# A change to a kernel

A Trainium2 kernel in raw Bass. Each change is traced through the code before it is run; then its result is given, and at the end why.

## The reference

~~~python
import numpy as np
import jax
import jax.numpy as jnp
def _softmax(x, axis=-1):
    return jax.nn.softmax(x, axis=axis)
def _gelu(x):
    return jax.nn.gelu(x, approximate=True)
def _silu(x):
    return jax.nn.silu(x)
def _sigmoid(x):
    return jax.nn.sigmoid(x)
def _layernorm(x, axis=-1, eps=1e-05):
    m = jnp.mean(x, axis=axis, keepdims=True)
    v = jnp.var(x, axis=axis, keepdims=True)
    return (x - m) / jnp.sqrt(v + eps)
def _scatter_add(tgt, idx, src, axis=0):
    return tgt.at[idx].add(src)
def _segment_sum(src, seg, n):
    return jax.ops.segment_sum(src, seg, n)
kernel_name = 'mk_rec_standalone_d1_rec_r8_8dce69'
def setup_inputs(seed: int=0):
    np.random.seed(seed)
    _w = jnp.asarray
    def _rec_inputs():
        import jax
        import jax.numpy as jnp
        _rk = jax.random.key(seed)
        r_inputs = -0.000520686 + 1.00062 * jax.random.normal(jax.random.fold_in(_rk, 1), (512, 32, 32), jnp.float32)
        return r_inputs
    r_inputs = _rec_inputs()
    def _L0_rec_setup():
        import jax, jax.numpy as jnp
        import numpy as np
        B, N, K = (256, 32, 32)
        CIN_SIZE = [128, 128]
        key = jax.random.key(seed)
        k1, k2, k3 = jax.random.split(key, 3)
        inputs = jax.random.normal(k1, (B, N, K), dtype=jnp.float32)
        W0 = jax.random.normal(k2, (N * N, CIN_SIZE[0]), dtype=jnp.float32) * 0.04
        W1 = jax.random.normal(k3, (N * CIN_SIZE[0], CIN_SIZE[1]), dtype=jnp.float32) * 0.02
        return {'inputs': inputs, 'W0': W0, 'W1': W1}
    _L0_rec_all = _L0_rec_setup()
    _L0_rec_in = {k: v for k, v in _L0_rec_all.items() if k in ('W0', 'W1')}
    del _L0_rec_all
    return {'r_inputs': r_inputs, 'L0_rec_W0': _L0_rec_in['W0'], 'L0_rec_W1': _L0_rec_in['W1']}
def reference(r_inputs, L0_rec_W0, L0_rec_W1):
    import jax
    import jax.numpy as jnp
    def _L0_rec_ref(inputs, W0, W1):
        import jax, jax.numpy as jnp
        import numpy as np
        B, N, K = (256, 32, 32)
        CIN_SIZE = [128, 128]
        b, n, k = inputs.shape
        x = inputs
        res = []
        for W in (W0, W1):
            prev = x.shape[1]
            z = jnp.einsum('bhd,bmd->bhmd', inputs, x).reshape(b, n * prev, k)
            x = jnp.einsum('bpd,pj->bjd', z, W)
            res.append(x)
        out = jnp.sum(jnp.concatenate(res, axis=1), axis=-1)
        return out
    y = _L0_rec_ref(r_inputs, L0_rec_W0, L0_rec_W1)
    return y
_drawn_inputs = setup_inputs
def setup_inputs(seed=0):
    import zlib
    import numpy as np
    out = dict(_drawn_inputs(seed))
    spreads = {}
    factors = {}
    for name, (base, spread) in spreads.items():
        noise = np.random.default_rng([zlib.crc32(name.encode()), seed]).standard_normal(out[name].shape)
        drawn = base * np.exp(spread * noise) if base else spread * noise
        out[name] = jnp.asarray(drawn.astype(out[name].dtype))
    for name, factor in factors.items():
        out[name] = (out[name] * factor).astype(out[name].dtype)
    return out
~~~

## The kernel

This version passes the check below.

~~~python
from contextlib import ExitStack
import concourse.bass as bass
from concourse import mybir
F32 = mybir.dt.float32
F32R = mybir.dt.float32r
ALU = mybir.AluOpType
ACT = mybir.ActivationFunctionType
P = 128
BATCH, FIELDS, DIMS = 512, 32, 32
J = 128
LANES = P // FIELDS
GROUP_B = P // DIMS
STEP_GROUPS = 4
STEP_B = GROUP_B * STEP_GROUPS
STEP_COLS = STEP_B * DIMS
STEPS = BATCH // STEP_B
CHUNK_B = P
CHUNK_STEPS = CHUNK_B // STEP_B
CHUNKS = BATCH // CHUNK_B
PAIRS = CHUNK_STEPS // 2
VIEW_START = [0, 12, 1, 0]
VIEW_STEP = [0, 1, 2, 2]
VIEWS = len(VIEW_START)
TILE_VIEWS = [(0, 1), (0, 2), (0, 3), (1, 2)]
TILES = len(TILE_VIEWS)
DIAGONAL = 2
TABLE_ROWS = FIELDS + max(a + s * (LANES - 1) for a, s in zip(VIEW_START, VIEW_STEP))
SPLIT_TILES = 3
HALVES = 2
TERMS = 4
LAST_PAIRS = FIELDS // 2
LAST_ROWS = TERMS * LAST_PAIRS
LAST_COLS = STEP_COLS // HALVES
GCOLS = (FIELDS + 1) * GROUP_B
W1_LOADS = 4
def field_of(view, r, lane):
    return (r + VIEW_START[view] + lane * VIEW_STEP[view]) % FIELDS
def cin_kernel(nc, x_table, x_last, x_dims, w0_upper, w0_lower, w0_last, signs, w1, out):
    with ExitStack() as ctx:
        def sb(name, shape, dt=F32):
            return ctx.enter_context(nc.sbuf_tensor(name, shape, dt))
        def sem(name):
            return ctx.enter_context(nc.semaphore(name))
        views = [sb(f"views{p}", [P, VIEWS, STEP_COLS]) for p in range(2)]
        factors = [sb(f"factors{p}", [P, 2, LAST_COLS]) for p in range(2)]
        z = [sb(f"z{p}", [P, TILES, STEP_COLS]) for p in range(2)]
        z_high = [sb(f"z_high{p}", [P, SPLIT_TILES, STEP_COLS], F32R) for p in range(2)]
        z_low = [sb(f"z_low{p}", [P, SPLIT_TILES, STEP_COLS], F32R) for p in range(2)]
        z_last = [sb(f"z_last{p}", [P, LAST_COLS]) for p in range(2)]
        z_last_high = [sb(f"z_last_high{p}", [P, LAST_COLS], F32R) for p in range(2)]
        z_last_terms = [sb(f"z_last_terms{p}", [P, LAST_COLS], F32R) for p in range(2)]
        xblock = [sb(f"xblock{p}", [P, STEP_GROUPS, FIELDS + 1, GROUP_B]) for p in range(2)]
        x_by_dim = sb("x_by_dim", [P, STEPS, STEP_GROUPS, FIELDS])
        x1_sb = sb("x1_sb", [P, STEP_COLS])
        x1_turned = sb("x1_turned", [P, STEP_GROUPS, J])
        g_sb = sb("g_sb", [P, FIELDS + 1, CHUNK_B])
        out_sb = sb("out_sb", [P, 2 * J])
        w0_sb = sb("w0_sb", [P, TILES, J])
        w0_lower_sb = sb("w0_lower_sb", [P, TILES, J])
        w0_high = sb("w0_high", [P, SPLIT_TILES, J], F32R)
        w0_low = sb("w0_low", [P, SPLIT_TILES, J], F32R)
        w0_last_sb = sb("w0_last_sb", [P, 2, J])
        w0_last_sum = sb("w0_last_sum", [P, J])
        w0_last_high = sb("w0_last_high", [P, J], F32R)
        w0_last_terms = sb("w0_last_terms", [P, HALVES, J], F32R)
        signs_sb = sb("signs_sb", [P, 2])
        w1_sb = sb("w1_sb", [P, FIELDS, J])
        ident = sb("ident", [P, P])
        x1_ps = [ctx.enter_context(nc.psum_tensor(f"x1_ps{p}", [P, STEP_COLS], F32)) for p in range(2)]
        turned_ps = ctx.enter_context(nc.psum_tensor("turned_ps", [P, STEP_GROUPS, J], F32))
        g_ps = [ctx.enter_context(nc.psum_tensor(f"g_ps{k}", [P, 512], F32)) for k in range(2)]
        out_ps = ctx.enter_context(nc.psum_tensor("out_ps", [P, 512], F32))
        views_loaded = [[sem(f"view{v}_loaded{p}") for v in range(VIEWS)] for p in range(2)]
        factors_loaded = [sem(f"factors_loaded{p}") for p in range(2)]
        x_by_dim_begun = sem("x_by_dim_begun")
        x_by_dim_loaded = sem("x_by_dim_loaded")
        w0_loaded = sem("w0_loaded")
        w1_loaded = sem("w1_loaded")
        w0_cleared = sem("w0_cleared")
        w0_folded = sem("w0_folded")
        w0_highs = sem("w0_highs")
        w0_lows = sem("w0_lows")
        constants_made = sem("constants_made")
        z_made = sem("z_made")
        z_highs = sem("z_highs")
        z_lows = sem("z_lows")
        xblock_made = sem("xblock_made")
        z_whole_used = sem("z_whole_used")
        x1_done = sem("x1_done")
        x1_copied = sem("x1_copied")
        x1_was_turned = sem("x1_was_turned")
        turned_copied = sem("turned_copied")
        g_done = sem("g_done")
        g_copied = sem("g_copied")
        out_done = sem("out_done")
        out_copied = sem("out_copied")
        out_stored = sem("out_stored")
        sp_turns = sem("sp_turns")
        pool_turns = sem("pool_turns")
        Z_OPS = 4
        PARTS = 3
        CONSTANTS = 1 + 2 + 1 + 2 * GROUP_B
        W0_FILLS = 2
        W0_LOADS = 1 + 2 + (LANES - 1) + 2
        block = ctx.enter_context(nc.Block())
        @block.sync
        def _(sp):
            def load_view(v, column, p):
                rows = bass.AP(x_table.tensor, x_table.offset + VIEW_START[v] * BATCH * DIMS + column,
                               [[BATCH * DIMS, FIELDS], [VIEW_STEP[v] * BATCH * DIMS, LANES], [1, STEP_COLS]])
                sp.dma_start(views[p][:, v, :], rows).then_inc(views_loaded[p][v], 16)
            def load_factors(step, p):
                sp.dma_start(factors[p][:, :, :].rearrange("p k c -> p (k c)"), x_last[step, :, :])\
                    .then_inc(factors_loaded[p], 16)
            def load_pair(i):
                for p in range(2):
                    step = i * 2 + p
                    used = (step - 2) * Z_OPS
                    sp.wait_ge(z_made, used + 2).then_inc(sp_turns, 1)
                    for v in (0, 3):
                        load_view(v, step * STEP_COLS, p)
                    sp.wait_ge(z_made, used + 3).then_inc(sp_turns, 1)
                    for v in (1, 2):
                        load_view(v, step * STEP_COLS, p)
                    sp.wait_ge(z_made, used + 4).then_inc(sp_turns, 1)
                    load_factors(step, p)
            for p in range(2):
                for v in range(VIEWS):
                    load_view(v, p * STEP_COLS, p)
                load_factors(p, p)
                if p == 0:
                    sp.dma_start(x_by_dim[:, 0:CHUNK_STEPS, :, :].rearrange("p s g h -> p (s g h)"),
                                 x_dims[:, 0:CHUNK_STEPS * P]).then_inc(x_by_dim_begun, 16)
            load_pair(1)
            sp.dma_start(x_by_dim[:, CHUNK_STEPS:, :, :].rearrange("p s g h -> p (s g h)"),
                         x_dims[:, CHUNK_STEPS * P:]).then_inc(x_by_dim_loaded, 16)
            with sp.Fori(2, STEPS // 2) as i:
                load_pair(i)
        @block.gpsimd
        def _(pool):
            pool.memset(w0_lower_sb[:, DIAGONAL, :], 0.0).then_inc(w0_cleared, 1)
            pool.memset(w0_last_terms[:, :, :].bitcast(F32), 0.0).then_inc(w0_cleared, 1)
            pool.memset(ident[:, :], 0.0).then_inc(constants_made, 1)
            for p in range(2):
                pool.memset(xblock[p][:, :, :, :], 0.0).then_inc(constants_made, 1)
            pool.wait_ge(constants_made, 3)
            pool.affine_select(out=ident[:, :], in_=ident[:, :], compare_op=ALU.not_equal, fill=1.0,
                               base=0, pattern=[[-1, P]], channel_multiplier=1).then_inc(constants_made, 1)
            for p in range(2):
                for b in range(GROUP_B):
                    pool.wait_ge(constants_made, 4 + p * GROUP_B + b)
                    pool.memset(xblock[p][b * DIMS:(b + 1) * DIMS, :, FIELDS, b:b + 1], 1.0)\
                        .then_inc(constants_made, 1)
            def block_diagonal(step, p, first=False):
                if not first:
                    pool.wait_ge(g_done, (step - 1) * 2).then_inc(pool_turns, 1)
                for b in range(GROUP_B):
                    rows = slice(b * DIMS, (b + 1) * DIMS)
                    if not (first and p == 0 and b == 0):
                        pool.wait_ge(xblock_made, step * GROUP_B + b).then_inc(pool_turns, 1)
                    pool.tensor_copy(xblock[p][rows, :, 0:FIELDS, b], x_by_dim[rows, bass.ds(step, 1), :, :]
                                     .rearrange("p s g h -> p (s g) h")).then_inc(xblock_made, 1)
            pool.wait_ge(constants_made, CONSTANTS)
            pool.wait_ge(x_by_dim_begun, 16)
            for p in range(2):
                block_diagonal(p, p, first=True)
            with pool.Fori(1, PAIRS) as i:
                for p in range(2):
                    block_diagonal(i * 2 + p, p)
            pool.wait_ge(x_by_dim_loaded, 16)
            with pool.Fori(PAIRS, STEPS // 2) as i:
                for p in range(2):
                    block_diagonal(i * 2 + p, p)
        @block.vector
        def _(dve):
            def products(step, p, i, first):
                loaded = (i + 1) * 16
                for v in range(3):
                    dve.wait_ge(views_loaded[p][v], loaded)
                dve.tensor_tensor(z[p][:, 0:2, :], views[p][:, 0:1, :].broadcast_to([P, 2, STEP_COLS]),
                                  views[p][:, 1:3, :], ALU.mult).then_inc(z_made, 1)
                dve.wait_ge(views_loaded[p][3], loaded)
                dve.tensor_tensor(z[p][:, 2, :], views[p][:, 0, :], views[p][:, 3, :], ALU.mult).then_inc(z_made, 1)
                if not first:
                    dve.wait_ge(z_whole_used, step - 1)
                dve.tensor_tensor(z[p][:, 3, :], views[p][:, 1, :], views[p][:, 2, :], ALU.mult).then_inc(z_made, 1)
                dve.wait_ge(factors_loaded[p], loaded)
                dve.tensor_tensor(z_last[p][:, :], factors[p][:, 0, :], factors[p][:, 1, :], ALU.mult).then_inc(z_made, 1)
            def lows(step, p):
                for part, tiles in enumerate((slice(0, 2), slice(2, 3))):
                    dve.wait_ge(z_highs, step * PARTS + part + 1)
                    dve.tensor_tensor(z_low[p][:, tiles, :], z[p][:, tiles, :], z_high[p][:, tiles, :].bitcast(F32),
                                      ALU.subtract).then_inc(z_lows, 1)
                dve.wait_ge(z_highs, step * PARTS + PARTS)
                dve.scalar_tensor_tensor(out=z_last_terms[p][:, :], in0=z_last_high[p][:, :].bitcast(F32),
                                         scalar=signs_sb[:, 0:1], in1=z_last[p][:, :], op0=ALU.mult, op1=ALU.add)\
                    .then_inc(z_lows, 1)
            def fold_weights():
                dve.wait_ge(w0_loaded, 16 * W0_LOADS)
                dve.tensor_tensor(w0_sb[:, :, :], w0_sb[:, :, :], w0_lower_sb[:, :, :], ALU.add)\
                    .then_inc(w0_folded, 1)
                dve.tensor_tensor(w0_last_sum[:, :], w0_last_sb[:, 0, :], w0_last_sb[:, 1, :], ALU.add)\
                    .then_inc(w0_folded, 1)
            def weight_lows():
                dve.wait_ge(w0_highs, 2)
                dve.tensor_tensor(w0_low[:, :, :], w0_sb[:, 0:SPLIT_TILES, :], w0_high[:, :, :].bitcast(F32),
                                  ALU.subtract).then_inc(w0_lows, 1)
                dve.wait_ge(w0_cleared, W0_FILLS)
                for half in range(HALVES):
                    rows = slice(half * LAST_ROWS, (half + 1) * LAST_ROWS)
                    dve.scalar_tensor_tensor(out=w0_last_terms[rows, half, :], in0=w0_last_high[rows, :].bitcast(F32),
                                             scalar=signs_sb[rows, 1:2], in1=w0_last_sum[rows, :],
                                             op0=ALU.mult, op1=ALU.add).then_inc(w0_lows, 1)
            products(0, 0, 0, True)
            fold_weights()
            lows(0, 0)
            weight_lows()
            products(1, 1, 0, True)
            lows(1, 1)
            with dve.Fori(1, STEPS // 2) as i:
                for p in range(2):
                    products(i * 2 + p, p, i, False)
                    lows(i * 2 + p, p)
        @block.scalar
        def _(act):
            act.dma_start(w0_sb[:, :, :].rearrange("p t j -> p (t j)"), w0_upper).then_inc(w0_loaded, 16)
            for tiles in (slice(0, DIAGONAL), slice(DIAGONAL + 1, TILES)):
                act.dma_start(w0_lower_sb[:, tiles, :], w0_lower[:, tiles, :]).then_inc(w0_loaded, 16)
            act.dma_start(w0_last_sb[:, :, :], w0_last).then_inc(w0_loaded, 16)
            act.dma_start(signs_sb[:, :], signs).then_inc(w0_loaded, 16)
            act.wait_ge(w0_cleared, 1)
            for lane in range(1, LANES):
                act.dma_start(w0_lower_sb[lane:lane + (FIELDS - 1) * LANES + 1:LANES, DIAGONAL, :],
                              w0_lower[lane:lane + (FIELDS - 1) * LANES + 1:LANES, DIAGONAL, :])\
                    .then_inc(w0_loaded, 16)
            def highs(step, p, parts=range(PARTS)):
                for part in parts:
                    if part < PARTS - 1:
                        tiles = (slice(0, 2), slice(2, 3))[part]
                        act.wait_ge(z_made, step * Z_OPS + part + 1)
                        act.activation(z_high[p][:, tiles, :], z[p][:, tiles, :], ACT.Copy).then_inc(z_highs, 1)
                    else:
                        act.wait_ge(z_made, step * Z_OPS + Z_OPS)
                        act.activation(z_last_high[p][:, :], z_last[p][:, :], ACT.Copy).then_inc(z_highs, 1)
            def x1_copy(step, p):
                act.wait_ge(x1_done, step + 1)
                act.activation(x1_sb[:, :], x1_ps[p][:, :], ACT.Copy).then_inc(x1_copied, 1)
            def turned_copy(step):
                act.wait_ge(x1_was_turned, step + 1)
                act.activation(x1_turned[:, :, :], turned_ps[:, :, :], ACT.Copy).then_inc(turned_copied, 1)
            def g_copies(step, chunk_step):
                for k in range(2):
                    act.wait_ge(g_done, step * 2 + k + 1)
                    source = g_ps[k][:, 0:2 * GCOLS].rearrange("p (g h b) -> p h g b", g=2, b=GROUP_B)
                    target = g_sb[:, :, bass.ds(chunk_step * STEP_B + k * 2 * GROUP_B, 2 * GROUP_B)]
                    act.activation(target.rearrange("p h (g b) -> p h g b", g=2), source, ACT.Copy)\
                        .then_inc(g_copied, 1)
            def store(c, first=False):
                act.wait_ge(out_done, c + 1)
                if not first:
                    act.wait_ge(out_stored, c * 16)
                act.activation(out_sb[:, :], out_ps[:, 0:2 * J], ACT.Copy).then_inc(out_copied, 1)
                act.wait_ge(out_copied, c + 1)
                act.dma_start(out[bass.ds(c * CHUNK_B, CHUNK_B), :], out_sb[:, :]).then_inc(out_stored, 16)
            def turn(step, p, chunk_step, finished=None, first=False, last=False):
                if chunk_step is not None:
                    x1_copy(step - 1, 1 - p)
                if not last:
                    highs(step + 1, 1 - p, range(1))
                if chunk_step is not None:
                    turned_copy(step - 1)
                if not last:
                    highs(step + 1, 1 - p, range(1, PARTS))
                if finished is not None:
                    store(finished, first)
                if chunk_step is not None:
                    g_copies(step - 1, chunk_step)
            def chunk_start(c, first=False):
                turn(c * CHUNK_STEPS, 0, CHUNK_STEPS - 1)
                turn(c * CHUNK_STEPS + 1, 1, 0, finished=c - 1, first=first)
            def chunk_rest(c, pairs):
                with act.Fori(1, pairs) as i:
                    for p in range(2):
                        turn(c * CHUNK_STEPS + i * 2 + p, p, i * 2 + p - 1)
            highs(0, 0)
            act.wait_ge(w0_folded, 2)
            act.activation(w0_high[:, :, :], w0_sb[:, 0:SPLIT_TILES, :], ACT.Copy).then_inc(w0_highs, 1)
            act.activation(w0_last_high[:, :], w0_last_sum[:, :], ACT.Copy).then_inc(w0_highs, 1)
            for k in range(W1_LOADS):
                part = slice(k * FIELDS // W1_LOADS, (k + 1) * FIELDS // W1_LOADS)
                act.dma_start(w1_sb[:, part, :], w1[:, part, :]).then_inc(w1_loaded, 16)
            turn(0, 0, None)
            turn(1, 1, 0)
            chunk_rest(0, PAIRS)
            chunk_start(1, first=True)
            chunk_rest(1, PAIRS)
            with act.Fori(2, CHUNKS - 1) as c:
                chunk_start(c)
                chunk_rest(c, PAIRS)
            chunk_start(CHUNKS - 1)
            chunk_rest(CHUNKS - 1, PAIRS - 1)
            turn(STEPS - 2, 0, CHUNK_STEPS - 3)
            turn(STEPS - 1, 1, CHUNK_STEPS - 2, last=True)
            x1_copy(STEPS - 1, 1)
            turned_copy(STEPS - 1)
            g_copies(STEPS - 1, CHUNK_STEPS - 1)
            store(CHUNKS - 1)
            act.wait_ge(out_stored, 16 * CHUNKS)
        @block.tensor
        def _(pe):
            def split_tile(x1, p, t, start=False):
                pe.matmul(x1, w0_high[:, t, :], z_low[p][:, t, :], start=start, stop=False)
                pe.matmul(x1, w0_low[:, t, :], z_high[p][:, t, :], start=False, stop=False)
                pe.matmul(x1, w0_high[:, t, :], z_high[p][:, t, :], start=False, stop=False)
            def layer0_begin(step, p):
                pe.wait_ge(z_lows, step * PARTS + 1)
                split_tile(x1_ps[p][:, :], p, 0, start=True)
                pe.matmul(x1_ps[p][:, :], w0_sb[:, SPLIT_TILES, :], z[p][:, SPLIT_TILES, :], start=False, stop=False)\
                    .then_inc(z_whole_used, 1)
            def layer0_end(step, p):
                split_tile(x1_ps[p][:, :], p, 1)
                pe.wait_ge(z_lows, step * PARTS + PARTS)
                for t in range(2, SPLIT_TILES):
                    split_tile(x1_ps[p][:, :], p, t)
                for half in range(HALVES):
                    last = pe.matmul(x1_ps[p][:, half * LAST_COLS:(half + 1) * LAST_COLS], w0_last_terms[:, half, :],
                                     z_last_terms[p][:, :], start=False, stop=(half == HALVES - 1))
                last.then_inc(x1_done, 1)
            def turn_x1(step):
                pe.wait_ge(x1_copied, step + 1)
                for g in range(STEP_GROUPS):
                    last = pe.transpose(turned_ps[:, g, :], x1_sb[:, g * P:(g + 1) * P], ident[:, :])
                last.then_inc(x1_was_turned, 1)
            def layer1_gram(step, p, first):
                pe.wait_ge(xblock_made, (step + 1) * GROUP_B)
                pe.wait_ge(turned_copied, step + 1)
                for g in range(STEP_GROUPS):
                    if g % 2 == 0 and not first:
                        pe.wait_ge(g_copied, step * 2 - 1 + g // 2)
                    last = pe.matmul(g_ps[g // 2][:, (g % 2) * GCOLS:(g % 2 + 1) * GCOLS], x1_turned[:, g, :],
                                     xblock[p][:, g, :, :].rearrange("p h b -> p (h b)"), start=True, stop=True)
                    if g % 2 == 1:
                        last.then_inc(g_done, 1)
            def output(c, first=False):
                pe.wait_ge(g_copied, (c + 1) * (2 * CHUNK_STEPS))
                if first:
                    pe.wait_ge(w1_loaded, 16 * W1_LOADS)
                else:
                    pe.wait_ge(out_copied, c)
                pe.matmul(out_ps[:, 0:J], g_sb[:, FIELDS, :], ident[:, :], start=True, stop=True)
                for h in range(FIELDS):
                    last = pe.matmul(out_ps[:, J:2 * J], g_sb[:, h, :], w1_sb[:, h, :],
                                     start=(h == 0), stop=(h == FIELDS - 1))
                last.then_inc(out_done, 1)
            def turn(step, p, finished=None, first=False):
                layer0_begin(step, p)
                turn_x1(step - 1)
                layer0_end(step, p)
                if finished is not None:
                    output(finished, first)
                layer1_gram(step - 1, 1 - p, first and finished is None)
            def chunk_start(c, first=False):
                turn(c * CHUNK_STEPS, 0)
                turn(c * CHUNK_STEPS + 1, 1, finished=c - 1, first=first)
            def chunk_rest(c):
                with pe.Fori(1, PAIRS) as i:
                    for p in range(2):
                        turn(c * CHUNK_STEPS + i * 2 + p, p)
            pe.wait_ge(w0_lows, 1 + HALVES)
            pe.wait_ge(constants_made, CONSTANTS)
            layer0_begin(0, 0)
            layer0_end(0, 0)
            turn(1, 1, first=True)
            chunk_rest(0)
            chunk_start(1, first=True)
            chunk_rest(1)
            with pe.Fori(2, CHUNKS) as c:
                chunk_start(c)
                chunk_rest(c)
            turn_x1(STEPS - 1)
            layer1_gram(STEPS - 1, 1, False)
            output(CHUNKS - 1)
def kernel(r_inputs, L0_rec_W0, L0_rec_W1):
    import numpy as np
    import concourse.bacc as bacc
    from concourse.bass_utils import run_bass_kernel_spmd
    x = np.ascontiguousarray(r_inputs)
    x_rows = x.transpose(1, 0, 2).reshape(FIELDS, BATCH * DIMS)
    table = x_rows[[f % FIELDS for f in range(TABLE_ROWS)]]
    grouped = x.reshape(STEPS, HALVES, STEP_GROUPS // HALVES, GROUP_B, FIELDS, DIMS)
    by_field = grouped.transpose(0, 1, 4, 2, 3, 5).reshape(STEPS, HALVES, 1, FIELDS, LAST_COLS)
    shape = (STEPS, HALVES, TERMS, LAST_PAIRS, LAST_COLS)
    factor = np.broadcast_to(by_field[:, :, :, :LAST_PAIRS], shape)
    partner = np.broadcast_to(by_field[:, :, :, LAST_PAIRS:], shape)
    x_by_dim = x.reshape(STEPS, STEP_GROUPS, GROUP_B, FIELDS, DIMS).transpose(2, 4, 0, 1, 3)
    w0 = np.asarray(L0_rec_W0)
    rows = [(r, lane) for r in range(FIELDS) for lane in range(LANES)]
    upper = [[field_of(a, r, l) * FIELDS + field_of(b, r, l) for a, b in TILE_VIEWS] for r, l in rows]
    lower = [[field_of(b, r, l) * FIELDS + field_of(a, r, l) for a, b in TILE_VIEWS] for r, l in rows]
    last = [[i * FIELDS + i + LAST_PAIRS, (i + LAST_PAIRS) * FIELDS + i]
            for _ in range(HALVES * TERMS) for i in range(LAST_PAIRS)]
    signs = [[-float(term // 2), -float(term % 2)]
             for _ in range(HALVES) for term in range(TERMS) for _ in range(LAST_PAIRS)]
    arrays = {
        "x_table": table,
        "x_last": np.concatenate([factor.reshape(STEPS, P, LAST_COLS), partner.reshape(STEPS, P, LAST_COLS)], axis=2),
        "x_dims": x_by_dim.reshape(P, STEPS * P),
        "w0_upper": w0[upper].reshape(P, TILES * J),
        "w0_lower": w0[lower],
        "w0_last": w0[last],
        "signs": np.array(signs, np.float32),
        "w1": np.asarray(L0_rec_W1).reshape(FIELDS, P, J).transpose(1, 0, 2),
    }
    arrays = {name: np.ascontiguousarray(a) for name, a in arrays.items()}
    nc = bacc.Bacc("TRN2", target_bir_lowering=False, num_devices=1)
    args = [nc.dram_tensor(name, a.shape, F32, kind="ExternalInput").ap() for name, a in arrays.items()]
    out = nc.dram_tensor("out", (BATCH, 2 * J), F32, kind="ExternalOutput").ap()
    cin_kernel(nc, *args, out)
    result = run_bass_kernel_spmd(nc, [arrays], core_ids=[0])
    return result.results[0]["out"]
~~~

## The check

Each version is built for the chip and then run in the instruction-level simulator with its race detector on. The run must end, and the outputs must be finite and agree with the reference within bounds. A version can fail by a data race, a semaphore race, a deadlock, NaN or inf, wrong values, a read of memory that it has not written, or a refusal by the build. The simulator fills memory that was never written with NaN and refuses most reads of bytes that still belong to an earlier tile. The race detector takes semaphore waits and drains, with what follows from them, as order. Queue order serves between TensorE's matmuls and transposes, except in the row-tile case below; on another engine it does not order a compute instruction's write after an earlier compute instruction's read, whatever the distance. It also counts as data races, when nothing orders them, two engines on one PSUM bank and 32-partition quadrant, reads included; two matmuls from different row tiles of one tiling mode into one bank and quadrant; and two Pool instructions in which different Q7 cores both read or both write the same 16 partitions, the cores being counted from each operand's start partition. A wait on an engine's compute instruction covers its earlier compute instructions. Most reads of SBUF or PSUM bytes last written under another tensor's name are refused, padding included.

## Change 1, to the kernel above

~~~diff
--- before.py
+++ after.py
@@ -33,9 +33,14 @@
 LAST_COLS = STEP_COLS // HALVES
 GCOLS = (FIELDS + 1) * GROUP_B
 W1_LOADS = 4
+W0_WHOLE_COLS = 2 * J
+W0_LAST = 2 * SPLIT_TILES * J
+W0_CONSTANTS = W0_LAST + 2 * J
+SIGN_Z, SIGN_W, ONCE = range(3)
+W0_REST_COLS = W0_CONSTANTS + 3
 def field_of(view, r, lane):
     return (r + VIEW_START[view] + lane * VIEW_STEP[view]) % FIELDS
-def cin_kernel(nc, x_table, x_last, x_dims, w0_upper, w0_lower, w0_last, signs, w1, out):
+def cin_kernel(nc, x_table, x_last, x_dims, w0_whole, w0_rest, w1, out):
     with ExitStack() as ctx:
         def sb(name, shape, dt=F32):
             return ctx.enter_context(nc.sbuf_tensor(name, shape, dt))
@@ -55,15 +60,15 @@
         x1_turned = sb("x1_turned", [P, STEP_GROUPS, J])
         g_sb = sb("g_sb", [P, FIELDS + 1, CHUNK_B])
         out_sb = sb("out_sb", [P, 2 * J])
-        w0_sb = sb("w0_sb", [P, TILES, J])
-        w0_lower_sb = sb("w0_lower_sb", [P, TILES, J])
+        w0_whole_sb = sb("w0_whole_sb", [P, 2, J])
+        w0_rest_sb = sb("w0_rest_sb", [P, W0_REST_COLS])
+        w0_unsplit = sb("w0_unsplit", [P, J])
+        w0_sum = sb("w0_sum", [P, SPLIT_TILES, J])
         w0_high = sb("w0_high", [P, SPLIT_TILES, J], F32R)
         w0_low = sb("w0_low", [P, SPLIT_TILES, J], F32R)
-        w0_last_sb = sb("w0_last_sb", [P, 2, J])
         w0_last_sum = sb("w0_last_sum", [P, J])
         w0_last_high = sb("w0_last_high", [P, J], F32R)
         w0_last_terms = sb("w0_last_terms", [P, HALVES, J], F32R)
-        signs_sb = sb("signs_sb", [P, 2])
         w1_sb = sb("w1_sb", [P, FIELDS, J])
         ident = sb("ident", [P, P])
         x1_ps = [ctx.enter_context(nc.psum_tensor(f"x1_ps{p}", [P, STEP_COLS], F32)) for p in range(2)]
@@ -72,12 +77,15 @@
         out_ps = ctx.enter_context(nc.psum_tensor("out_ps", [P, 512], F32))
         views_loaded = [[sem(f"view{v}_loaded{p}") for v in range(VIEWS)] for p in range(2)]
         factors_loaded = [sem(f"factors_loaded{p}") for p in range(2)]
-        x_by_dim_begun = sem("x_by_dim_begun")
-        x_by_dim_loaded = sem("x_by_dim_loaded")
-        w0_loaded = sem("w0_loaded")
+        x_by_dim_loaded = [sem(f"x_by_dim_loaded{c}") for c in range(CHUNKS)]
+        w0_whole_loaded = sem("w0_whole_loaded")
+        w0_rest_loaded = sem("w0_rest_loaded")
         w1_loaded = sem("w1_loaded")
         w0_cleared = sem("w0_cleared")
+        w0_added = sem("w0_added")
         w0_folded = sem("w0_folded")
+        table_ready = sem("table_ready")
+        w0_unsplit_made = sem("w0_unsplit_made")
         w0_highs = sem("w0_highs")
         w0_lows = sem("w0_lows")
         constants_made = sem("constants_made")
@@ -96,12 +104,9 @@
         out_copied = sem("out_copied")
         out_stored = sem("out_stored")
         sp_turns = sem("sp_turns")
-        pool_turns = sem("pool_turns")
         Z_OPS = 4
         PARTS = 3
         CONSTANTS = 1 + 2 + 1 + 2 * GROUP_B
-        W0_FILLS = 2
-        W0_LOADS = 1 + 2 + (LANES - 1) + 2
         block = ctx.enter_context(nc.Block())
         @block.sync
         def _(sp):
@@ -117,28 +122,34 @@
                     step = i * 2 + p
                     used = (step - 2) * Z_OPS
                     sp.wait_ge(z_made, used + 2).then_inc(sp_turns, 1)
-                    for v in (0, 3):
+                    for v in (1, 2):
                         load_view(v, step * STEP_COLS, p)
                     sp.wait_ge(z_made, used + 3).then_inc(sp_turns, 1)
-                    for v in (1, 2):
+                    for v in (0, 3):
                         load_view(v, step * STEP_COLS, p)
                     sp.wait_ge(z_made, used + 4).then_inc(sp_turns, 1)
                     load_factors(step, p)
+            def load_x_by_dim(c):
+                sp.dma_start(x_by_dim[:, c * CHUNK_STEPS:(c + 1) * CHUNK_STEPS, :, :]
+                             .rearrange("p s g h -> p (s g h)"),
+                             x_dims[:, c * CHUNK_STEPS * P:(c + 1) * CHUNK_STEPS * P])\
+                    .then_inc(x_by_dim_loaded[c], 16)
             for p in range(2):
-                for v in range(VIEWS):
+                for v in (1, 2, 0, 3):
                     load_view(v, p * STEP_COLS, p)
                 load_factors(p, p)
-                if p == 0:
-                    sp.dma_start(x_by_dim[:, 0:CHUNK_STEPS, :, :].rearrange("p s g h -> p (s g h)"),
-                                 x_dims[:, 0:CHUNK_STEPS * P]).then_inc(x_by_dim_begun, 16)
-            load_pair(1)
-            sp.dma_start(x_by_dim[:, CHUNK_STEPS:, :, :].rearrange("p s g h -> p (s g h)"),
-                         x_dims[:, CHUNK_STEPS * P:]).then_inc(x_by_dim_loaded, 16)
-            with sp.Fori(2, STEPS // 2) as i:
+            load_x_by_dim(0)
+            with sp.Fori(1, 1 + W1_LOADS) as i:
                 load_pair(i)
+                first = (i - 1) * (FIELDS // W1_LOADS)
+                sp.dma_start(w1_sb[:, bass.ds(first, FIELDS // W1_LOADS), :],
+                             w1[:, bass.ds(first, FIELDS // W1_LOADS), :]).then_inc(w1_loaded, 16)
+            for c in range(1, CHUNKS):
+                load_x_by_dim(c)
+                with sp.Fori(c * PAIRS + 1, min((c + 1) * PAIRS + 1, STEPS // 2)) as i:
+                    load_pair(i)
         @block.gpsimd
         def _(pool):
-            pool.memset(w0_lower_sb[:, DIAGONAL, :], 0.0).then_inc(w0_cleared, 1)
             pool.memset(w0_last_terms[:, :, :].bitcast(F32), 0.0).then_inc(w0_cleared, 1)
             pool.memset(ident[:, :], 0.0).then_inc(constants_made, 1)
             for p in range(2):
@@ -151,41 +162,25 @@
                     pool.wait_ge(constants_made, 4 + p * GROUP_B + b)
                     pool.memset(xblock[p][b * DIMS:(b + 1) * DIMS, :, FIELDS, b:b + 1], 1.0)\
                         .then_inc(constants_made, 1)
-            def block_diagonal(step, p, first=False):
-                if not first:
-                    pool.wait_ge(g_done, (step - 1) * 2).then_inc(pool_turns, 1)
-                for b in range(GROUP_B):
-                    rows = slice(b * DIMS, (b + 1) * DIMS)
-                    if not (first and p == 0 and b == 0):
-                        pool.wait_ge(xblock_made, step * GROUP_B + b).then_inc(pool_turns, 1)
-                    pool.tensor_copy(xblock[p][rows, :, 0:FIELDS, b], x_by_dim[rows, bass.ds(step, 1), :, :]
-                                     .rearrange("p s g h -> p (s g) h")).then_inc(xblock_made, 1)
-            pool.wait_ge(constants_made, CONSTANTS)
-            pool.wait_ge(x_by_dim_begun, 16)
-            for p in range(2):
-                block_diagonal(p, p, first=True)
-            with pool.Fori(1, PAIRS) as i:
-                for p in range(2):
-                    block_diagonal(i * 2 + p, p)
-            pool.wait_ge(x_by_dim_loaded, 16)
-            with pool.Fori(PAIRS, STEPS // 2) as i:
-                for p in range(2):
-                    block_diagonal(i * 2 + p, p)
         @block.vector
         def _(dve):
+            def constant(which, rows=slice(0, P)):
+                return w0_rest_sb[rows, W0_CONSTANTS + which:W0_CONSTANTS + which + 1]
             def products(step, p, i, first):
                 loaded = (i + 1) * 16
-                for v in range(3):
+                for v in (1, 2):
                     dve.wait_ge(views_loaded[p][v], loaded)
+                if not first:
+                    dve.wait_ge(z_whole_used, step - 1)
+                dve.tensor_tensor(z[p][:, 3, :], views[p][:, 1, :], views[p][:, 2, :], ALU.mult).then_inc(z_made, 1)
+                dve.wait_ge(views_loaded[p][0], loaded)
                 dve.tensor_tensor(z[p][:, 0:2, :], views[p][:, 0:1, :].broadcast_to([P, 2, STEP_COLS]),
                                   views[p][:, 1:3, :], ALU.mult).then_inc(z_made, 1)
                 dve.wait_ge(views_loaded[p][3], loaded)
                 dve.tensor_tensor(z[p][:, 2, :], views[p][:, 0, :], views[p][:, 3, :], ALU.mult).then_inc(z_made, 1)
-                if not first:
-                    dve.wait_ge(z_whole_used, step - 1)
-                dve.tensor_tensor(z[p][:, 3, :], views[p][:, 1, :], views[p][:, 2, :], ALU.mult).then_inc(z_made, 1)
                 dve.wait_ge(factors_loaded[p], loaded)
-                dve.tensor_tensor(z_last[p][:, :], factors[p][:, 0, :], factors[p][:, 1, :], ALU.mult).then_inc(z_made, 1)
+                dve.tensor_tensor(z_last[p][:, :], factors[p][:, 0, :], factors[p][:, 1, :], ALU.mult)\
+                    .then_inc(z_made, 1)
             def lows(step, p):
                 for part, tiles in enumerate((slice(0, 2), slice(2, 3))):
                     dve.wait_ge(z_highs, step * PARTS + part + 1)
@@ -193,25 +188,31 @@
                                       ALU.subtract).then_inc(z_lows, 1)
                 dve.wait_ge(z_highs, step * PARTS + PARTS)
                 dve.scalar_tensor_tensor(out=z_last_terms[p][:, :], in0=z_last_high[p][:, :].bitcast(F32),
-                                         scalar=signs_sb[:, 0:1], in1=z_last[p][:, :], op0=ALU.mult, op1=ALU.add)\
+                                         scalar=constant(SIGN_Z), in1=z_last[p][:, :], op0=ALU.mult, op1=ALU.add)\
                     .then_inc(z_lows, 1)
             def fold_weights():
-                dve.wait_ge(w0_loaded, 16 * W0_LOADS)
-                dve.tensor_tensor(w0_sb[:, :, :], w0_sb[:, :, :], w0_lower_sb[:, :, :], ALU.add)\
-                    .then_inc(w0_folded, 1)
-                dve.tensor_tensor(w0_last_sum[:, :], w0_last_sb[:, 0, :], w0_last_sb[:, 1, :], ALU.add)\
+                dve.wait_ge(w0_rest_loaded, 16)
+                both = w0_rest_sb[:, 0:W0_LAST].rearrange("p (u t j) -> p u t j", u=2, j=J)
+                dve.tensor_tensor(w0_sum[:, :, :], both[:, 0, :, :], both[:, 1, :, :], ALU.add).then_inc(w0_added, 1)
+                dve.tensor_tensor(w0_last_sum[:, :], w0_rest_sb[:, W0_LAST:W0_LAST + J],
+                                  w0_rest_sb[:, W0_LAST + J:W0_LAST + 2 * J], ALU.add).then_inc(w0_folded, 1)
+                dve.wait_ge(w0_added, 1)
+                dve.tensor_scalar(w0_sum[:, DIAGONAL, :], w0_sum[:, DIAGONAL, :], constant(ONCE), None, ALU.mult)\
                     .then_inc(w0_folded, 1)
             def weight_lows():
                 dve.wait_ge(w0_highs, 2)
-                dve.tensor_tensor(w0_low[:, :, :], w0_sb[:, 0:SPLIT_TILES, :], w0_high[:, :, :].bitcast(F32),
+                dve.tensor_tensor(w0_low[:, :, :], w0_sum[:, :, :], w0_high[:, :, :].bitcast(F32),
                                   ALU.subtract).then_inc(w0_lows, 1)
-                dve.wait_ge(w0_cleared, W0_FILLS)
+                dve.wait_ge(w0_cleared, 1)
                 for half in range(HALVES):
                     rows = slice(half * LAST_ROWS, (half + 1) * LAST_ROWS)
                     dve.scalar_tensor_tensor(out=w0_last_terms[rows, half, :], in0=w0_last_high[rows, :].bitcast(F32),
-                                             scalar=signs_sb[rows, 1:2], in1=w0_last_sum[rows, :],
+                                             scalar=constant(SIGN_W, rows), in1=w0_last_sum[rows, :],
                                              op0=ALU.mult, op1=ALU.add).then_inc(w0_lows, 1)
             products(0, 0, 0, True)
+            dve.wait_ge(w0_whole_loaded, 16)
+            dve.tensor_tensor(w0_unsplit[:, :], w0_whole_sb[:, 0, :], w0_whole_sb[:, 1, :], ALU.add)\
+                .then_inc(w0_unsplit_made, 1)
             fold_weights()
             lows(0, 0)
             weight_lows()
@@ -223,21 +224,16 @@
                     lows(i * 2 + p, p)
         @block.scalar
         def _(act):
-            act.dma_start(w0_sb[:, :, :].rearrange("p t j -> p (t j)"), w0_upper).then_inc(w0_loaded, 16)
-            for tiles in (slice(0, DIAGONAL), slice(DIAGONAL + 1, TILES)):
-                act.dma_start(w0_lower_sb[:, tiles, :], w0_lower[:, tiles, :]).then_inc(w0_loaded, 16)
-            act.dma_start(w0_last_sb[:, :, :], w0_last).then_inc(w0_loaded, 16)
-            act.dma_start(signs_sb[:, :], signs).then_inc(w0_loaded, 16)
-            act.wait_ge(w0_cleared, 1)
-            for lane in range(1, LANES):
-                act.dma_start(w0_lower_sb[lane:lane + (FIELDS - 1) * LANES + 1:LANES, DIAGONAL, :],
-                              w0_lower[lane:lane + (FIELDS - 1) * LANES + 1:LANES, DIAGONAL, :])\
-                    .then_inc(w0_loaded, 16)
+            act.dma_start(w0_whole_sb[:, :, :].rearrange("p u j -> p (u j)"), w0_whole).then_inc(w0_whole_loaded, 16)
+            act.dma_start(w0_rest_sb[:, :], w0_rest).then_inc(w0_rest_loaded, 16)
+            act.wait_ge(constants_made, 1)
+            act.activation(out_sb[:, 0:1], ident[:, 0:1], ACT.Copy).then_inc(table_ready, 1)
+            act.wait_ge(table_ready, 1)
             def highs(step, p, parts=range(PARTS)):
                 for part in parts:
                     if part < PARTS - 1:
                         tiles = (slice(0, 2), slice(2, 3))[part]
-                        act.wait_ge(z_made, step * Z_OPS + part + 1)
+                        act.wait_ge(z_made, step * Z_OPS + part + 2)
                         act.activation(z_high[p][:, tiles, :], z[p][:, tiles, :], ACT.Copy).then_inc(z_highs, 1)
                     else:
                         act.wait_ge(z_made, step * Z_OPS + Z_OPS)
@@ -248,6 +244,12 @@
             def turned_copy(step):
                 act.wait_ge(x1_was_turned, step + 1)
                 act.activation(x1_turned[:, :, :], turned_ps[:, :, :], ACT.Copy).then_inc(turned_copied, 1)
+            def block_diagonal(step, p):
+                for b in range(GROUP_B):
+                    rows = slice(b * DIMS, (b + 1) * DIMS)
+                    act.activation(xblock[p][rows, :, 0:FIELDS, b],
+                                   x_by_dim[rows, bass.ds(step, 1), :, :].rearrange("p s g h -> p (s g) h"),
+                                   ACT.Copy).then_inc(xblock_made, 1)
             def g_copies(step, chunk_step):
                 for k in range(2):
                     act.wait_ge(g_done, step * 2 + k + 1)
@@ -271,6 +273,7 @@
                     turned_copy(step - 1)
                 if not last:
                     highs(step + 1, 1 - p, range(1, PARTS))
+                block_diagonal(step, p)
                 if finished is not None:
                     store(finished, first)
                 if chunk_step is not None:
@@ -284,19 +287,21 @@
                         turn(c * CHUNK_STEPS + i * 2 + p, p, i * 2 + p - 1)
             highs(0, 0)
             act.wait_ge(w0_folded, 2)
-            act.activation(w0_high[:, :, :], w0_sb[:, 0:SPLIT_TILES, :], ACT.Copy).then_inc(w0_highs, 1)
+            act.activation(w0_high[:, :, :], w0_sum[:, :, :], ACT.Copy).then_inc(w0_highs, 1)
             act.activation(w0_last_high[:, :], w0_last_sum[:, :], ACT.Copy).then_inc(w0_highs, 1)
-            for k in range(W1_LOADS):
-                part = slice(k * FIELDS // W1_LOADS, (k + 1) * FIELDS // W1_LOADS)
-                act.dma_start(w1_sb[:, part, :], w1[:, part, :]).then_inc(w1_loaded, 16)
+            act.wait_ge(constants_made, CONSTANTS)
+            act.wait_ge(x_by_dim_loaded[0], 16)
             turn(0, 0, None)
             turn(1, 1, 0)
             chunk_rest(0, PAIRS)
+            act.wait_ge(x_by_dim_loaded[1], 16)
             chunk_start(1, first=True)
             chunk_rest(1, PAIRS)
+            act.wait_ge(x_by_dim_loaded[2], 16)
             with act.Fori(2, CHUNKS - 1) as c:
                 chunk_start(c)
                 chunk_rest(c, PAIRS)
+            act.wait_ge(x_by_dim_loaded[CHUNKS - 1], 16)
             chunk_start(CHUNKS - 1)
             chunk_rest(CHUNKS - 1, PAIRS - 1)
             turn(STEPS - 2, 0, CHUNK_STEPS - 3)
@@ -308,15 +313,18 @@
             act.wait_ge(out_stored, 16 * CHUNKS)
         @block.tensor
         def _(pe):
-            def split_tile(x1, p, t, start=False):
-                pe.matmul(x1, w0_high[:, t, :], z_low[p][:, t, :], start=start, stop=False)
+            def split_tile(x1, p, t):
+                pe.matmul(x1, w0_high[:, t, :], z_low[p][:, t, :], start=False, stop=False)
                 pe.matmul(x1, w0_low[:, t, :], z_high[p][:, t, :], start=False, stop=False)
                 pe.matmul(x1, w0_high[:, t, :], z_high[p][:, t, :], start=False, stop=False)
-            def layer0_begin(step, p):
+            def layer0_begin(step, p, first=False):
+                pe.wait_ge(z_made, step * Z_OPS + 1)
+                pe.matmul(x1_ps[p][:, :], w0_unsplit[:, :], z[p][:, SPLIT_TILES, :], start=True, stop=False)\
+                    .then_inc(z_whole_used, 1)
+                if first:
+                    pe.wait_ge(w0_lows, 1 + HALVES)
                 pe.wait_ge(z_lows, step * PARTS + 1)
-                split_tile(x1_ps[p][:, :], p, 0, start=True)
-                pe.matmul(x1_ps[p][:, :], w0_sb[:, SPLIT_TILES, :], z[p][:, SPLIT_TILES, :], start=False, stop=False)\
-                    .then_inc(z_whole_used, 1)
+                split_tile(x1_ps[p][:, :], p, 0)
             def layer0_end(step, p):
                 split_tile(x1_ps[p][:, :], p, 1)
                 pe.wait_ge(z_lows, step * PARTS + PARTS)
@@ -366,10 +374,10 @@
                 with pe.Fori(1, PAIRS) as i:
                     for p in range(2):
                         turn(c * CHUNK_STEPS + i * 2 + p, p)
-            pe.wait_ge(w0_lows, 1 + HALVES)
+            pe.wait_ge(w0_unsplit_made, 1)
+            layer0_begin(0, 0, first=True)
+            layer0_end(0, 0)
             pe.wait_ge(constants_made, CONSTANTS)
-            layer0_begin(0, 0)
-            layer0_end(0, 0)
             turn(1, 1, first=True)
             chunk_rest(0)
             chunk_start(1, first=True)
@@ -395,20 +403,25 @@
     x_by_dim = x.reshape(STEPS, STEP_GROUPS, GROUP_B, FIELDS, DIMS).transpose(2, 4, 0, 1, 3)
     w0 = np.asarray(L0_rec_W0)
     rows = [(r, lane) for r in range(FIELDS) for lane in range(LANES)]
-    upper = [[field_of(a, r, l) * FIELDS + field_of(b, r, l) for a, b in TILE_VIEWS] for r, l in rows]
-    lower = [[field_of(b, r, l) * FIELDS + field_of(a, r, l) for a, b in TILE_VIEWS] for r, l in rows]
+    def pairs(tiles, turned):
+        fields = [[(field_of(a, r, lane), field_of(b, r, lane)) for a, b in tiles] for r, lane in rows]
+        return w0[[[m * FIELDS + h if turned else h * FIELDS + m for h, m in row] for row in fields]]
     last = [[i * FIELDS + i + LAST_PAIRS, (i + LAST_PAIRS) * FIELDS + i]
             for _ in range(HALVES * TERMS) for i in range(LAST_PAIRS)]
-    signs = [[-float(term // 2), -float(term % 2)]
-             for _ in range(HALVES) for term in range(TERMS) for _ in range(LAST_PAIRS)]
+    row_constants = np.zeros((P, 3), np.float32)
+    for row, (half, term, pair) in enumerate(np.ndindex(HALVES, TERMS, LAST_PAIRS)):
+        row_constants[row, SIGN_Z] = -(term // 2)
+        row_constants[row, SIGN_W] = -(term % 2)
+        row_constants[row, ONCE] = 0.5 if row % LANES == 0 else 1.0
+    both = [pairs(TILE_VIEWS[:SPLIT_TILES], False), pairs(TILE_VIEWS[:SPLIT_TILES], True)]
+    rest = [a.reshape(P, SPLIT_TILES * J) for a in both] + [w0[last].reshape(P, 2 * J), row_constants]
+    whole = [pairs(TILE_VIEWS[SPLIT_TILES:], turned).reshape(P, J) for turned in (False, True)]
     arrays = {
         "x_table": table,
         "x_last": np.concatenate([factor.reshape(STEPS, P, LAST_COLS), partner.reshape(STEPS, P, LAST_COLS)], axis=2),
         "x_dims": x_by_dim.reshape(P, STEPS * P),
-        "w0_upper": w0[upper].reshape(P, TILES * J),
-        "w0_lower": w0[lower],
-        "w0_last": w0[last],
-        "signs": np.array(signs, np.float32),
+        "w0_whole": np.concatenate(whole, axis=1),
+        "w0_rest": np.concatenate(rest, axis=1),
         "w1": np.asarray(L0_rec_W1).reshape(FIELDS, P, J).transpose(1, 0, 2),
     }
     arrays = {name: np.ascontiguousarray(a) for name, a in arrays.items()}
~~~

### Trace

1. The hunks, in the diff's order.
 - Constants: W0_WHOLE_COLS = 256, W0_LAST = 768, W0_CONSTANTS = 1024, W0_REST_COLS = 1027. The kernel's arguments change.
 - Buffers: `w0_sb`, `w0_lower_sb`, `w0_last_sb` and `signs_sb` become `w0_whole_sb`, `w0_rest_sb`, `w0_unsplit` and `w0_sum`.
 - Semaphores: `x_by_dim_loaded[4]`, `w0_whole_loaded`, `w0_rest_loaded`, `w0_added`, `table_ready` and `w0_unsplit_made` arrive; `x_by_dim_begun`, `w0_loaded` and `pool_turns` go.
 - SP: views load in the order 1, 2, 0, 3; `x_by_dim` loads per chunk; W1 loads move here.
 - Pool: the clear of the lower weights and `block_diagonal` go.
 - DVE: `products` writes z tile 3 first; weight folding uses the new buffers.
 - ACT: two weight DMAs, a one-column activation from `ident`, shifted `highs` waits, and `block_diagonal`.
 - PE: the unsplit tile comes first with `start=True`, waiting on `z_made`.
 - Host: the arrays are repacked.

2. View reloads. Each step has four z operations: tile 3 (views 1, 2), tiles 0 and 1 (views 0, 1, 2), tile 2 (views 0, 3), then factors. SP waits `used + 2` before reloading 1 and 2, and `used + 3` before 0 and 3. For step 2, used = 0, so the waits are 2, 3 and 4. For step 16, used = 56 and they are 58, 59, 60. For step 31, used = 116 and they are 118, 119, 120. In each case the last reader of the views has signalled. Closed by the waits for `used + 2`, `used + 3` and `used + 4`.

3. SP progress. The loop 1..4 loads steps 2 to 9 and the four quarters of W1, `first` = 0, 8, 16, 24. Then chunk 1 of `x_by_dim` and pairs 5..8, chunk 2 and pairs 9..12, chunk 3 and pairs 13..15. Can ACT's wait on `x_by_dim_loaded[1]` stall the loads before it? Pair 4 needs `z_made` 32 at most, the end of step 7's products; those need `highs(6)` from ACT's turn 5, whereas ACT waits for chunk 1 only after turn 7. The later chunks have the same spacing. W1's total, 64, is waited for at PE's turn 9, after the chunk 0 loop. No cycle appears.

4. z overwritten on DVE. Is `products(step)` ordered after the reads in `lows(step-2)`, since queue order does not do that? `lows(step-1)` waits on `z_highs`, which ACT raised after `z_made` of step-1, and that instruction follows `lows(step-2)` on DVE. A wait covers earlier instructions, so the writes are ordered. Tile 3 is read by PE: `dve.wait_ge(z_whole_used, step - 1)` now stands before the first product, and step 2 waits for 1, step 0's matmul. PE reaches that matmul without needing step 2's products, so it is no deadlock. `highs` waits of +2, +3 and +4 match the new order of tiles.

5. x1 banks on PE. The `start=True` matmul now waits only for `z_made >= step*4 + 1`, no longer for `z_lows`. Can it overwrite `x1_ps[p]` while ACT still reads step-2's result, a bank conflict? PE's own turn(step-1) ran `turn_x1(step-2)` with `pe.wait_ge(x1_copied, step - 1)` in effect, the end of exactly that read. For step 2 that is `x1_copied >= 1`; for step 31 it is 30. Steps 0 and 1 meet fresh banks. The start clears the whole 512-column bank on all four quadrants, as the Trainium skill describes in its PSUM page, and all later matmuls accumulate. Closed.

6. `xblock` by ACT. The first write follows `act.wait_ge(constants_made, CONSTANTS)`, with 1 + 2 + 1 + 8 = 12 increments, so the zeros and ones are in place. `turn(step)` overwrites `xblock[p]`, last read by the gram of step-2. ACT's turn(step-1) ended in `g_copies(step-2, ...)`, which waits `g_done >= 2*step - 2`, both halves. Steps 0 and 1 are first uses. PE's gram waits `(step + 1) * GROUP_B`: 4, then 64 at step 15, then 128 at step 31, and turn 31 still runs `block_diagonal`. Row slices start at 0, 32, 64 and 96. Each chunk's source load is awaited before the chunk's first turn.

7. Weights. `w0_rest_sb` arrives by one DMA and DVE waits 16. The in-place scaling of `w0_sum[:, DIAGONAL, :]` follows `dve.wait_ge(w0_added, 1)`. ACT waits `w0_folded` 2 and DVE's low part waits `w0_highs` 2. At lane 0 the diagonal tile pairs a field with itself, so the two rows are equal and 0.5 gives the row once; `row % LANES == 0` picks those rows. Pointer scalars use the same rows as their tensors. `w0_last_terms` still has its clear, and the remaining increment meets `dve.wait_ge(w0_cleared, 1)`. PE waits on `w0_unsplit_made` and, before the split tiles, on `w0_lows` 3.

8. The added activation on ACT: `act.wait_ge(constants_made, 1)` then `act.activation(out_sb[:, 0:1], ident[:, 0:1], ACT.Copy).then_inc(table_ready, 1)`. Its read follows the zero memset, the first increment, so the bytes are written. Its write to `out_sb` is ordered with later ACT writes by `act.wait_ge(table_ready, 1)`.

9. Who else touches `ident`? Pool continues with `pool.wait_ge(constants_made, 3)` and `pool.affine_select(out=ident[:, :], in_=ident[:, :], ...)`, which rewrites all of `ident`, column 0 included. Is that write after ACT's read? The three increments it needs are all Pool's own memsets. `table_ready` is waited for only by ACT, and no Pool wait remains on any semaphore other than `constants_made`. ACT's wait for 1 places the read after the memset but gives no upper bound: on some schedule the activation reads while the select writes.

10. Does anything order them the other way, the select first? That would need ACT to wait for 4, and it waits for 1 there; the wait for 12 comes much later. So the read and the write are unordered in both directions. The Trainium skill's overview says engines run in parallel and synchronize only through semaphores, so the distance of two `xblock` memsets is no order. The read value itself is harmless, since `store` overwrites `out_sb`.

11. Forecast. Views, z, PSUM, `xblock` and the host arithmetic close. What remains is the ACT read of `ident[:, 0:1]` against Pool's in-place `affine_select`, a missing edge at the very start of the kernel that holds whatever the timing. A data race report is expected.

Verdict before the run: it fails with a data race (chance of passing: 5 in 100).

### Result

The version failed with a data race.

~~~text
RaceCondition: Single-core race (core 0)
READ(ident) without proper synchronization with prior op WRITE(ident) which is Pool instruction #10, but this READ is only synchronized with Pool instructions through #6.
Prior Instruction I-400 :  PL TensorScalarAffineSelect out=[dt.float32@ident_set:[[128, 128], [1, 128]]] in=[R[Pool_val_1065353216_401], dt.float32@ident_set:[[128, 128], [1, 128]]] base=0 pattern=[[-1, 128]] channel_multiplier=1 compare_op=AluOpType.not_equal fill_value=nan  update:S[constants_made]++1
Current Instruction I-533 : ACT Activation wait:S[constants_made]>=1 out=[dt.float32@out_sb_set:[[256, 128], [1, 1]]] in=[dt.float32@ident_set:[[128, 128], [1, 1]], 0, 1, 0] func=ActivationFunctionType.Copy  update:S[table_ready]++1
~~~

## Trying a fix

Step 9 found it: Pool #10 in the message is the `affine_select` writing `ident`, and I-533 is ACT's one-column read, waiting `constants_made>=1`, hence synchronized only through #6. The read needs the select's own increment, the fourth, so the wait must count 4.

~~~diff
--- before.py
+++ after.py
@@ -227,5 +227,5 @@
             act.dma_start(w0_whole_sb[:, :, :].rearrange("p u j -> p (u j)"), w0_whole).then_inc(w0_whole_loaded, 16)
             act.dma_start(w0_rest_sb[:, :], w0_rest).then_inc(w0_rest_loaded, 16)
-            act.wait_ge(constants_made, 1)
+            act.wait_ge(constants_made, 4)
             act.activation(out_sb[:, 0:1], ident[:, 0:1], ACT.Copy).then_inc(table_ready, 1)
             act.wait_ge(table_ready, 1)
~~~

Increments 1 to 3 are Pool's memsets and the fourth is the select, so the read follows every write of `ident`; later Pool writes touch only `xblock`. Increment 5 is issued after Pool itself waits for 4, so it is ordered after the counted ones. Pool waits on nothing from ACT, so no cycle arises, and both weight DMAs are already issued. The remaining risk is a second fault that the early stop hid, in the reordered views or `xblock` on ACT. Chance of passing: 90 in 100.

The patched version passed the check.

The run confirms that the read now follows the select; the patched version was not run on a chip. The patch cures the fault, but the activation and ACT's later work also wait for the select and for the two `xblock` memsets before it. "the wait must count 4" is too strong: reading a buffer that Pool does not rewrite, or making Pool wait for `table_ready` before the select, would also order it.

## Why change 1 failed

The rule comes from the stated check: a read and another engine's write of the same bytes need a semaphore wait or a drain, or what follows from one, between them. The Trainium skill's architecture page agrees that engines synchronize only through semaphores. Before the change ACT never touched `ident`; its readers on PE came after `pe.wait_ge(constants_made, CONSTANTS)`, that is 12.

On a chip (not run) the code shows no harm to the result: the copied column goes only to `out_sb`, which `store` overwrites whole before its DMA, and ACT does not alter `ident`. Only the checker objects.

The trace in hindsight. Steps 9 and 10 decided it and hold: the select is the fourth `constants_made` increment, and no Pool wait depends on ACT. Step 10 also saw that the copied value is overwritten by `store`. The trace named no second fault. The view reloads, z, x1 banks, `xblock` and weight folding of steps 2 to 7 stand unchanged in the patched version, which passed; that settles those doubts for the simulator, as the failing run alone does not.

To carry over. When a warm-up instruction is added that reads a buffer another engine initializes in several stages, check that its wait covers the last of those writes to the bytes it reads, or that the later writer waits for the read; a wait on the first stage alone does not order the read with the later writes.
